# A change to a kernel

A Trainium2 kernel in raw Bass. Each change is traced through the code before it is run; then its result is given, and at the end why.

## The inputs

From the reference program:

~~~python
kernel_name = 'mk_seq_postln_d2_jaxref_r8_f1b02a'
~~~

The reference program's inputs, by name, type and shape:

~~~text
L0_attn_x: float32 [4, 1024, 128]
L0_attn_mask: int32 [4, 256]
L0_attn_Wq: float32 [128, 128]
L0_attn_bq: float32 [128]
L0_attn_Wk: float32 [128, 128]
L0_attn_bk: float32 [128]
L0_attn_Wv: float32 [128, 128]
L0_attn_bv: float32 [128]
L0_attn_Wo: float32 [128, 128]
L0_attn_bo: float32 [128]
L0_ffn_Wq: float32 [128, 2560]
L0_ffn_Wkv: float32 [128, 5120]
L0_ffn_Ws: float32 [128, 40]
L0_ffn_Wd: float32 [128, 40]
L0_ffn_Wo: float32 [64, 640]
L1_attn_Wq: float32 [128, 128]
L1_attn_bq: float32 [128]
L1_attn_Wk: float32 [128, 128]
L1_attn_bk: float32 [128]
L1_attn_Wv: float32 [128, 128]
L1_attn_bv: float32 [128]
L1_attn_Wo: float32 [128, 128]
L1_attn_bo: float32 [128]
L1_ffn_w_r: float32 [128, 1]
L1_ffn_b_r: float32 [1]
L1_ffn_W1: float32 [128, 512]
L1_ffn_b1: float32 [512]
L1_ffn_W2: float32 [512, 128]
L1_ffn_b2: float32 [128]
~~~

## The kernel

This version passes the check below. Parts that the changes do not touch are left out, as marked.

~~~python
import concourse.bass as bass
from concourse import mybir
from contextlib import ExitStack, nullcontext
F32 = mybir.dt.float32
F32R = mybir.dt.float32r
BF16 = mybir.dt.bfloat16
I32 = mybir.dt.int32
ALU = mybir.AluOpType
ACT = mybir.ActivationFunctionType
AX = mybir.AxisListType
P = 128
B, T, D = 4, 1024, 128
NT = T // P
HALF = 512
# ... lines 15 to 18 left out
class Steps:
    def __init__(self, eng, sem, base=0):
        self.eng, self.sem, self.base, self.n = eng, sem, base, 0
    def done(self, ins):
# ... lines 23 to 27 left out
    def settle_apart(self):
        self.settle()
        self.eng.sem_inc(self.sem, 1)
        self.n += 1
    def link(self, ins):
        self.done(ins)
        self.settle()
def layer_norm_parts(nc, st, y, out, stats, mv, rs, tmp):
    for half in range(2):
        for t in range(4 * half, 4 * half + 4):
            st.done(nc.vector.bn_stats(stats[:, t, :], y[:, t, :]))
        yield
    st.settle_apart()
    for t in range(NT):
        st.done(nc.vector.bn_aggr(mv[:, t, :], stats[:, t, :]))
# ... lines 43 to 54 left out
    for half in range(2):
        for t in range(4 * half, 4 * half + 4):
            st.done(nc.vector.tensor_scalar(out[:, t, :], y[:, t, :], mv[:, t, 0:1], rs[:, t:t + 1],
# ... lines 58 to 113 left out
class ExpertFront:
    NH, E, DH, TOP = 8, 5, 64, 3
    NG = 2 * NH
    HALF_W = 3 * DH // 2 * E
    GATE_STEPS = 2 + 4 + 2 * (E - 1) + 4 + 1 + 4
    HALVES = ((0, HALF), (HALF, T))
    def __init__(self, nc, ctx, signals, I, tag):
        NH, E, NG = self.NH, self.E, self.NG
        self.nc, self.I, self.tag = nc, I, tag
        held = lambda name, shape: ctx.enter_context(nc.sbuf_tensor(tag + name, shape, F32))
        self.picked, self.xT = held("picked", [P, 2, NT, NH * E]), held("xT", [P, T])
        self.base = self.end = nc.sbuf_base
        sb, sem = self.place, signals.names(tag)
        self.w = sb("w", [P, 2, 2, 2, self.HALF_W], F32R)
        self.raw_w = sb("raw_w", [P, 2, self.HALF_W])
        self.wg = sb("wg", [P, NG * E])
        self.xh, self.xl = sb("xh", [P, 2, T], F32R), sb("xl", [P, 2, T], F32R)
        self.gate = sb("gate", [P, NT, NG * E])
        self.g15 = sb("g15", [P, 2, NT, NH, 3, E])
        self.beats = sb("beats", [P, NT * NG, E, E], BF16)
        self.mask = sb("mask", [P, NT * NG, E])
        self.w_in, self.raw_in, self.w_high, self.w_low = map(sem, ("w_in", "raw_in", "w_high", "w_low"))
        self.w_kept, self.w_back = ([sem(f"{name}{par}") for par in range(2)] for name in ("w_kept", "w_back"))
        self.split_w = nc.dram_tensor(tag + "split_w", [NH, P, 2, 2, self.HALF_W], F32).ap()
        self.clear, self.x_high, self.x_low, self.steps = map(sem, ("clear", "x_high", "x_low", "steps"))
# ... lines 139 to 145 left out
    def load_gates(self, sp):
        at = self.NH * self.E
# ... lines 148 to 171 left out
    def low_weights(self, pool, n, par):
        pool.wait_ge(self.w_high, n + 1)
        self.nc.gpsimd.tensor_tensor(self.w[:, par, 1, :, :], self.raw_w[:, :, :], self.w[:, par, 0, :, :].bitcast(F32), ALU.subtract).then_inc(self.w_low, 1)
    def zero_beats(self):
        own = self.beats[:, :, :, :].rearrange("p c a b -> p c (a b)")[:, :, 0:self.E * self.E:self.E + 1]
        self.nc.gpsimd.memset(own, 0.0).then_inc(self.clear, 1)
    def exps(self, r, bank):
        return self.nc.scalar.activation(self.gate[:, 4 * r:4 * r + 4, :], bank[:, 0:4 * self.NG * self.E].rearrange("p (t c) -> p t c", t=4), ACT.Exp, scale=-1.0)
# ... lines 180 to 186 left out
    def gate_parts(self, dve, b, shares_done=None):
        nc, gate, beats, mask, picked = self.nc, self.gate, self.beats, self.mask, self.picked
        NH, E, NG, DH = self.NH, self.E, self.NG, self.DH
        st = Steps(dve, self.steps, self.GATE_STEPS * b)
        gb = gate[:, :, :]
        st.done(nc.vector.tensor_scalar(gb, gb, 1.0, None, ALU.add))
        yield
        st.settle_apart()
        for t in range(0, NT, 2):
            st.done(nc.vector.reciprocal(gb[:, t:t + 2, :], gb[:, t:t + 2, :]))
            yield
        st.settle()
        g = gb.rearrange("p t (g e) -> p (t g) e", e=E)
        for e in range(E):
            for lo, hi, op in ((0, e, ALU.is_ge), (e + 1, E, ALU.is_gt)):
                if lo < hi:
                    st.done(nc.vector.tensor_tensor(beats[:, :, e, lo:hi], g[:, :, lo:hi], g[:, :, e:e + 1].broadcast_to([P, NT * NG, hi - lo]), op))
                    yield
        st.settle()
        for c in range(0, NT * NG, NT * NG // 4):
            some = slice(c, c + NT * NG // 4)
            st.done(nc.vector.reduce_sum(mask[:, some, :], beats[:, some, :, :], AX.X))
            yield
        st.settle()
        st.done(nc.vector.tensor_scalar(mask[:, :, :], mask[:, :, :], float(self.TOP), None, ALU.is_lt))
# ... lines 212 to 216 left out
        st.done(nc.vector.tensor_copy(picked[:, b % 2, :, :], m[:, :, 1, :]))
        yield
        by_head = lambda a: a.rearrange("p t (h e) -> p t h e", e=E)
        gs, gd = by_head(gb[:, :, 0:NH * E]), by_head(gb[:, :, NH * E:])
        laid = self.g15[:, b % 2, :, :, :, :]
        for j in (1, 2):
            st.done(nc.vector.tensor_tensor(laid[:, :, :, j, :], gs, by_head(m[:, :, 0, :]), ALU.mult))
            yield
        st.done(nc.vector.scalar_tensor_tensor(laid[:, :, :, 0, :], gd, float(DH) ** -0.5, by_head(m[:, :, 1, :]), ALU.mult, ALU.mult))
        st.settle()
        assert st.n == self.GATE_STEPS, st.n
def linear_into(nc, x_dram, out, ps, ident, I, place, signals, front):
    ctx = ExitStack()
    with ctx:
        sb = lambda name, shape, dt=F32: ctx.enter_context(nc.sbuf_tensor("a_" + name, shape, dt))
        sem = signals.names("a_")
# ... lines 233 to 256 left out
        ident_in, qk_in, mask_in, v_in, o_in, ones_rdy, zeroed = map(sem, ("ident_in", "qk_in", "mask_in", "v_in", "o_in", "ones", "zeroed"))
        filled, used_act, used_dve = map(sem, ("filled", "used_act", "used_dve"))
        qk_rdy, apart_rdy, v_laid, scan_rdy, qs_rdy = map(sem, ("qk", "apart", "v_laid", "scan", "qs"))
        score_ps, masked, state_ps, state_rdy, num_ps = map(sem, ("score_ps", "masked", "state_ps", "state", "num_ps"))
        taken, masked_last = map(sem, ("taken", "masked_last"))
        share_rdy, vals_rdy, xb_rdy, moments, newton, normed = map(sem, ("share", "vals", "xb", "moments", "newton", "normed"))
# ... lines 263 to 298 left out
        def _(sp):
# ... lines 300 to 303 left out
            for dst, src in ((wq, "L0_attn_Wq"), (wk, "L0_attn_Wk")):
                sp.dma_start(dst[:, :], I[src]).then_inc(qk_in, 16)
            for dst, src in ((bq, "L0_attn_bq"), (bk, "L0_attn_bk")):
                sp.dma_start(dst[:, :], I[src].rearrange("(p o) -> p o", o=1)).then_inc(qk_in, 16)
            sp.dma_start(wv[:, :], I["L0_attn_Wv"]).then_inc(v_in, 16)
            sp.dma_start(bv_all[:, :], I["L0_attn_bv"].rearrange("(o n) -> o n", o=1).broadcast_to([P, D])).then_inc(v_in, 16)
            for dst, src in ((place_of, "place_of"), (later, "later"), (same, "same"), (heads, "heads")):
                sp.dma_start(dst[:, :], I[src]).then_inc(mask_in, 16)
# ... lines 312 to 320 left out
        def _(pool):
# ... lines 322 to 329 left out
            def inverse_roots(b):
# ... lines 331 to 339 left out
                st.done(nc.gpsimd.tensor_scalar(shift[:, :], shift[:, :], -1.0, None, ALU.mult))
# ... lines 341 to 365 left out
            for b in range(B):
                for c in range(NT):
# ... lines 368 to 378 left out
                    if c == 6 and b in (1, 2):
                        front.low_weights(pool, b - 1, b - 1)
# ... lines 381 to 387 left out
        def _(act):
            nc.scalar.preload_act_table(ACT.Exp)
            def piece(n, kind, b, half):
# ... lines 391 to 396 left out
                elif kind in ("q", "k"):
# ... lines 398 to 405 left out
                elif kind == "turn_k":
# ... lines 407 to 410 left out
                elif kind == "turn_next":
                    nc.scalar.copy(front.xT[:, cols], bank).then_inc(used_act, 1)
                elif kind == "gates":
# ... lines 414 to 417 left out
                elif kind == "turn_share":
                    nc.scalar.copy(share_rows[:, :], bank[:, 0:P]).then_inc(used_act, 1)
                elif kind == "spread":
# ... lines 421 to 469 left out
        def _(pe):
            def piece(n, kind, b, half):
# ... lines 472 to 481 left out
                elif kind in ("q", "k"):
# ... lines 483 to 486 left out
                elif kind == "v":
# ... lines 488 to 492 left out
                elif kind == "turn_k":
# ... lines 494 to 497 left out
                elif kind == "turn_next":
# ... lines 499 to 502 left out
                elif kind == "gates":
# ... lines 504 to 506 left out
                    for j in range(4):
                        t = 4 * half + j
                        last = nc.tensor.matmul(bank[:, j * front.NG * front.E:(j + 1) * front.NG * front.E], front.xT[:, t * P:(t + 1) * P], front.wg[:, :], start=True, stop=True)
                elif kind == "turn_share":
                    pe.wait_ge(share_rdy, b + 1)
                    last = nc.tensor.transpose(bank[:, 0:P], share[:, :], ident[:, :])
                elif kind == "spread":
# ... lines 514 to 516 left out
                elif kind == "den":
# ... lines 518 to 522 left out
                elif kind == "project":
# ... lines 524 to 530 left out
            def scores(n):
# ... lines 532 to 536 left out
                for g in range(NG):
                    if n and g < MASKED:
                        pe.wait_ge(masked, MASKED * (n - 1) + g + 1)
                    elif n:
# ... lines 541 to 593 left out
        def _(dve):
# ... lines 595 to 648 left out
            def moment_parts(b):
# ... lines 650 to 654 left out
                for t in range(NT):
                    st.done(nc.vector.bn_stats(stats[:, t, :], y[:, t, :]))
                yield
                st.settle()
                for t in range(NT):
                    st.done(nc.vector.bn_aggr(mv[:, t, :], stats[:, t, :]))
# ... lines 661 to 663 left out
                st.done(nc.vector.tensor_scalar(rs[:, :].bitcast(I32), tmp[:, 0, :].bitcast(I32), -0.5, float(0x5F3759DF), ALU.mult, ALU.add))
# ... lines 665 to 722 left out
def switch_attention(nc, x, kept, ps, ident, I, place, signals, past, front, lead, recips, with_max, tag):
    NH, E, DH, TOP = 8, 5, 64, 3
    ED = E * DH
    U = 2 * NT
    HD2 = DH // 2
    HALF_W = 3 * HD2 * E
    NG = 2 * NH
    HALVES = ((0, HALF), (HALF, T))
    SPLIT = ((0, 0), (1, 0), (0, 1))
    ctx = ExitStack()
    with ctx:
        sb = lambda name, shape, dt=F32: ctx.enter_context(nc.sbuf_tensor(tag + name, shape, dt))
        sem = signals.names(tag)
        out = x
        ready = front is not None
        if not ready:
            front = ExpertFront(nc, ctx, signals, I, tag)
        sb("front", [P, (front.end - front.base) // 4])
        w, wg, xh, xl, g15, picked, xT = front.w, front.wg, front.xh, front.xl, front.g15, front.picked, front.xT
        gated = sb("gated", [P, 2, 2, HALF_W])
        assert lead is None or lead.needs <= nc.sbuf_base
        tok = sb("tok", [P, 4, 3, NT, DH])
        kk = sb("kk", [P, 2, 2, 2, HALF], F32R)
        qq = sb("qq", [P, 2, 2, HALF], F32R)
        probs = sb("probs", [P, 4, T])
        psum = sb("psum", [P, 2, T])
        acc = sb("acc", [P, HALF])
        z = [sb("z0", [P, NT, E, DH]), None]
        assert lead is None or lead.needs_later <= nc.sbuf_base
        z[1] = sb("z1", [P, NT, E, DH])
        wo = sb("wo", [P, 3, D])
        ones = sb("ones", [P, P])
        o = sb("o", [P, NT, DH])
        sums = o[:, 0:4, :].rearrange("p t d -> p (t d)")
        share = sb("share", [P, NT, E, DH])
        zT = sb("zT", [P, 3, HALF])
        yT = zT[:, 0, :]
        y = xT[:, :].rearrange("p (t c) -> p t c", t=NT)
        stats, mv, rs, tmp = sb("stats", [P, NT, 6]), sb("mv", [P, NT, 2]), sb("rs", [P, NT]), sb("tmp", [P, 2, NT])
        shift = sb("shift", [P, NT])
        if with_max:
            mx, neg_max = sb("mx", [P, NT]), sb("neg_max", [1, T])
            max_ps, max_rdy, neg_ps, neg_rdy = map(sem, ("max_ps", "max", "neg_ps", "neg"))
# ... lines 766 to 772 stand in the diff
        sum_sb, sumT_ps = map(sem, ("sum_sb", "sumT_ps"))
        acc_sb, sum_ps, recip_rdy, accT_ps, o_rdy = map(sem, ("acc_sb", "sum_ps", "recip_rdy", "accT_ps", "o_rdy"))
        share_rdy, zT_ps, zT_sb, y_rdy = map(sem, ("share_rdy", "zT_ps", "zT_sb", "y_rdy"))
        z_rdy = [sem("z_rdy0"), sem("z_rdy1")]
        norm_steps = sem("norm_steps")
        moments, newton, normed, z_last = map(sem, ("moments", "newton", "normed", "z_last"))
        proj_b = [ps[:, 0, :], ps[:, 1, :], ps[:, 6, :], ps[:, 7, :]]
        turn_b, acc_b = ps[:, 2, :], ps[:, 3, :]
        last_b = [ps[:, 2 + k, :] for k in range(6)] + [ps[:, k, :] for k in range(4)]
        sum_b = ps[:, 1, 0:2 * P]
        score_b = [ps[:, i:i + 2, :].rearrange("p a n -> p (a n)") for i in (4, 6)]
        MULT0, TOK0, EXP0, PV0, PSUM0, SUM0 = 2, 2, 2, 4, NT - 1, 2
        ACC0 = ACCT0 = SUMT0 = O0 = SHARE0 = Z0 = ZT0 = 1
        SHARES = NT * E
        MOMENT_STEPS, NEWTON_STEPS = 2 * NT + 2, 14
        GATE_STEPS = front.GATE_STEPS
        OUT_STEPS = 10
        Z_COPIES = 8
        WAYS = len(proj_b)
        def picked_of(b, h):
            return picked[:, b % 2, :, h * E:(h + 1) * E]
        def batches(eng, body):
            for b in range(B):
                body(b, b == 0, b == B - 1)
        def run_periods(eng, period):
            def batch(b, first, last):
                for h in range(NH):
                    period(b * NH + h, b, h, h % 2,
                           before=(b - 1, NH - 1) if h == 0 else (b, h - 1),
                           ahead=(h + 2) % NH,
                           start=first and h == 0,
                           has_next=not (last and h == NH - 1),
                           projecting=not (last and h >= NH - 2),
                           splitting=not (last and h + 3 >= NH),
                           slots=slots_of(b, h, first, last),
# ... lines 808 to 827 left out
        def _(sp):
            if kept is not None:
                sp.dma_start(kept[:, :, :], x[:, :, :]).then_inc(x_kept, 16)
            if not ready:
# ... lines 832 to 834 left out
            for e in range(E):
# ... lines 836 to 843 left out
            def batch(b, first, last):
                for h in range(NH):
# ... lines 846 to 850 left out
                    if NH <= n + 3 < B * NH:
                        sp.wait_ge(proj_ps, U * (n + 2))
# ... lines 853 to 859 left out
            if lead is not None:
                sp.wait_ge(proj_ps, U * B * NH)
                sp.wait_ge(tok_rdy, TOK0 + NT * B * NH)
# ... lines 863 to 865 left out
        def _(pool):
            if past is not None:
                past.clear(pool)
            pool.sem_inc(psum_rdy, PSUM0)
            for half in range(2):
                pool.sem_inc(z_rdy[half], Z0)
            nc.gpsimd.memset(ones[:, :], 1.0).then_inc(clear, 1)
            if not ready:
# ... lines 874 to 877 left out
                    pool.wait_ge(sum_ps, SUM0 + n - 1)
                    prev = probs[:, 0, :]
                else:
                    pool.wait_ge(psum_rdy, PSUM0 + (NT - 1) * n + i - 1)
                    prev = psum[:, par, :]
                nc.gpsimd.tensor_tensor(psum[:, par, :], prev, probs[:, i % 4, :], ALU.add).then_inc(psum_rdy, 1)
            def add_share(half, n, b, h):
                pool.wait_ge(share_rdy, SHARE0 + SHARES * n + SHARES // 2 * (half + 1))
                if h == 0:
                    pool.sem_inc(z_rdy[half], 1)
                    return
                pool.wait_ge(z_rdy[half], Z0 + n)
                some = slice(half * (NT // 2), (half + 1) * (NT // 2))
                zf, sf = (a.rearrange("p t e d -> p (t e d)") for a in (z[b % 2][:, some, :, :], share[:, some, :, :]))
                nc.gpsimd.tensor_tensor(zf, zf, sf, ALU.add).then_inc(z_rdy[half], 1)
            def period(n, b, h, par, before, ahead, start, has_next, projecting, splitting, slots, norm_last, gates_next):
                for i in range(1, NT):
                    add_probs(n, par, i)
                    if i == 3 and norm_last and h == 6:
                        inverse_roots(b - 1)
                    if i == 1 and n >= 2:
                        add_share(1, n - 2, *((b, h - 2) if h >= 2 else (b - 1, NH - 2 + h)))
                    if i == 5 and n + 3 < NH:
                        front.low_weights(pool, n + 3, 1 - par)
                    if i == 7 and not start:
                        add_share(0, n - 1, *before)
            def inverse_roots(b):
                pool.wait_ge(moments, MOMENT_STEPS * (b + 1))
                st = Steps(pool, newton, NEWTON_STEPS * b)
                var, half_step = tmp[:, 0, :], tmp[:, 1, :]
                for _ in range(3):
                    st.link(nc.gpsimd.tensor_tensor(half_step, rs[:, :], rs[:, :], ALU.mult))
                    st.link(nc.gpsimd.tensor_tensor(half_step, half_step, var, ALU.mult))
                    st.link(nc.gpsimd.tensor_scalar(half_step, half_step, -0.5, 1.5, ALU.mult, ALU.add))
                    st.link(nc.gpsimd.tensor_tensor(rs[:, :], half_step, rs[:, :], ALU.mult))
# ... lines 913 to 920 stand in the diff
                pool.wait_ge(proj_ps, U * B * NH)
                pool.wait_ge(tok_rdy, TOK0 + NT * B * NH)
                lead.values(pool)
                pool.wait_ge(pv_done, PV0 + NT * B * NH)
        @block.scalar
        def _(act):
            nc.scalar.preload_act_table(ACT.Exp)
            act.sem_inc(exp_rdy, EXP0)
            act.sem_inc(acc_sb, ACC0)
            act.sem_inc(share_rdy, SHARE0)
            def high_weights(n, par):
                if not (isinstance(n, int) and n < 2):
                    act.wait_ge(proj_ps, U * (n - 1))
                front.high_weights(act, n, par)
            def turned_x(b, r):
                act.wait_ge(xT_ps, 2 * b + r + 1)
                if r == 0 and not (isinstance(b, int) and b == 0):
                    act.wait_ge(x_low, 2 * b)
                    act.wait_ge(normed, NT * max(b - 2, 0))
                lo, hi = HALVES[r]
                nc.scalar.copy(xT[:, lo:hi], turn_b).then_inc(xT_sb, 1)
            def gate_exps(b, r):
                act.wait_ge(gate_ps, 2 * b + r + 1)
                if not (isinstance(b, int) and b == 0):
                    act.wait_ge(steps, GATE_STEPS * b)
                front.exps(r, turn_b).then_inc(gate_exp, 1)
            def split_x(b):
                act.wait_ge(xT_sb, 2 * b + 2)
                if b >= 2:
                    act.wait_ge(proj_ps, U * NH * (b - 1))
                front.split_high(b)
            def copy_keys(n, par):
                act.wait_ge(turn_ps, 2 * n + 1)
                nc.scalar.copy(kk[:, par, 0, 0, :], turn_b).then_inc(high_rdy, 1)
            def copy_queries(n, par):
# ... lines 956 to 961 left out
            def gated_share(n, b, h, ts):
# ... lines 963 to 968 left out
                for t in ts:
                    dst = z[b % 2][:, t, :, :] if h == 0 else share[:, t, :, :]
                    for e in range(E):
                        nc.scalar.activation(dst[:, e, :], o[:, t, :], ACT.Copy, scale=picked[:, b % 2, t, h * E + e:h * E + e + 1]).then_inc(share_rdy, 1)
# ... lines 973 to 996 left out
            def copy_slot(slots, name):
                if name in slots:
# ... lines 999 to 1001 left out
                    elif k < 2:
# ... lines 1003 to 1028 left out
            if ready:
                act.sem_inc(xT_sb, 2)
                act.sem_inc(gate_exp, 2)
# ... lines 1032 to 1052 left out
                nc.scalar.copy(last_y(half), last_b[6 + half]).then_inc(zT_sb, 1)
        @block.tensor
        def _(pe):
            pe.sem_inc(pv_done, PV0)
            pe.sem_inc(sum_ps, SUM0)
            pe.sem_inc(sumT_ps, SUMT0)
            pe.sem_inc(accT_ps, ACCT0)
            pe.sem_inc(zT_ps, ZT0)
            def prepare(b, k):
                r = k % 2
                if k == 2:
                    pe.wait_ge(xT_sb, 2 * b + 2)
                    pe.wait_ge(w_in, 16 * 2)
                for j in range(4):
                    t = 4 * r + j
                    if k < 2:
                        last = nc.tensor.transpose(turn_b[:, j * P:(j + 1) * P], x[:, b * NT + t, :], ident[:, :])
                    else:
                        last = nc.tensor.matmul(turn_b[:, j * NG * E:(j + 1) * NG * E], xT[:, t * P:(t + 1) * P], wg[:, :], start=True, stop=True)
                last.then_inc(xT_ps if k < 2 else gate_ps, 1)
            def prepared(b, k):
                pe.wait_ge(xT_sb if k < 2 else gate_exp, 2 * b + k % 2 + 1)
            def project(n, par, t, x_of, new_x):
                if t == 0:
                    front.weights_ready(pe, n)
                if t % 4 == 0 and new_x:
                    pe.wait_ge(x_low, 2 * x_of + t // 4 + 1)
                for j in range(2):
                    u = 2 * t + j
                    pe.wait_ge(mult, MULT0 + max(U * n + u - WAYS + 1, 0))
                    if t == 2 and j == 1 and n >= 3:
                        pe.wait_ge(sum_sb, n - 2)
                    if u % WAYS >= 2 and n >= 2:
                        pe.wait_ge(exp_rdy, EXP0 + NT * (n - 2) + t - 1)
                    for i, (a, part) in enumerate(((xh, 0), (xl, 0), (xh, 1))):
# ... lines 1088 to 1094 stand in the diff
            def turn_queries(n):
                pe.wait_ge(k_low, n + 1)
                turn(n, 0)
            def turn(n, j):
                for p in range(NT // 2):
                    last = nc.tensor.transpose(turn_b[:, p * P:(p + 1) * P], tok[:, n % 4, j, 2 * p:2 * p + 2, :].rearrange("p a d -> p (a d)"), ident[:, :])
                last.then_inc(turn_ps, 1)
            def scores(n, par, i, has_next):
                if i == 0:
                    pe.wait_ge(q_low, n + 1)
                    pe.wait_ge(swapped[par], 32 * (n // 2 + 1))
                if i % 2 or i == 0 and with_max:
                    pe.wait_ge(mult, MULT0 + min(U * (n + 2) + 4 * (i // 2 + 1), U * B * NH))
                if i == 0:
                    if with_max:
                        query_max(n, par, has_next)
                pe.wait_ge(exp_rdy, EXP0 + NT * n + i - 1)
                for c, (k_part, q_part) in enumerate(SPLIT):
                    for side, (lo, hi) in enumerate(HALVES):
                        rows = slice(DH * side, DH * side + DH)
                        last = nc.tensor.matmul(score_b[i % 2][:, lo:hi], kk[rows, par, k_part, (side + i) % 2, i // 2 * P:(i // 2 + 1) * P], qq[rows, par, q_part, :],
                                                start=(c == 0), stop=(c == 2 and not with_max))
                if with_max:
                    for lo, hi in HALVES:
                        last = nc.tensor.matmul(score_b[i % 2][:, lo:hi], ones[0:1, :], neg_max[:, lo:hi], start=False, stop=True)
                last.then_inc(score_ps, 1)
            def query_max(n, par, has_next):
                pe.wait_ge(exp_rdy, EXP0 + NT * n)
                for qt in range(NT):
                    if qt >= 2:
                        pe.wait_ge(max_rdy, NT * n + qt - 1)
                    rows = slice(DH * (qt // 4), DH * (qt // 4) + DH)
                    for side, (lo, hi) in enumerate(HALVES):
                        for c, (k_part, q_part) in enumerate(SPLIT):
                            last = nc.tensor.matmul(score_b[qt % 2][:, lo:hi], qq[rows, par, q_part, qt % 4 * P:(qt % 4 + 1) * P], kk[rows, par, k_part, side, :],
# ... lines 1130 to 1141 left out
            def products(n, par, i):
# ... lines 1143 to 1145 left out
                for half, (lo, hi) in enumerate(HALVES):
                    last = nc.tensor.matmul(acc_b[DH * half:DH * half + DH, :], tok[:, n % 4, 2, i, :], probs[:, i % 4, lo:hi], start=(i == 0), stop=(i == NT - 1))
                last.then_inc(pv_done, 1)
            def sum_probs(n, par):
                pe.wait_ge(psum_rdy, PSUM0 + (NT - 1) * (n + 1))
                pe.wait_ge(mult, MULT0 + min(U * (n + 3) + 4, U * B * NH))
# ... lines 1152 to 1165 left out
            def project_out_step(b, k):
                half, kind = k // 5, k % 5
                if k == 0:
                    for part in range(2):
                        pe.wait_ge(z_rdy[part], Z0 + NH * (b + 1))
# ... lines 1171 to 1175 left out
                elif kind == 3:
                    pe.wait_ge(wo_in, 16 * E)
# ... lines 1178 to 1188 left out
            def slot(slots, name, n):
                if name in slots:
# ... lines 1191 to 1194 left out
                    elif kind == "prepare":
# ... lines 1196 to 1207 left out
            def period(n, b, h, par, before, ahead, start, has_next, projecting, splitting, slots, norm_last, gates_next):
                for p in range(NT // 2):
# ... lines 1210 to 1235 left out
                    for k in lead_pieces(n, p):
                        if k == 0:
                            pe.wait_ge(mult, MULT0 + U * B * NH)
                            pe.wait_ge(normed, NT)
                        lead.multiply(pe, k)
            if ready:
                pe.sem_inc(xT_ps, 2)
                pe.sem_inc(gate_ps, 2)
# ... lines 1244 to 1258 left out
            turn_sums(last_n)
            turn_acc(last_n)
            if lead is not None:
                pe.wait_ge(wo_in, 16 * E)
                return
            pe.wait_ge(o_rdy, O0 + B * NH)
            pe.wait_ge(mult, MULT0 + U * B * NH)
            pe.wait_ge(exp_rdy, EXP0 + NT * B * NH)
            pe.wait_ge(wo_in, 16 * E)
            for k in range(6):
                half, c = k // 3, k % 3
                n_rows = min(P, ED - c * P)
                if c == 0:
                    pe.wait_ge(z_last, ED // DH * 4 * (half + 1))
                for j in range(4):
                    flat = z[(B - 1) % 2][:, 4 * half + j, :, :].rearrange("p e d -> p (e d)")
                    last = nc.tensor.transpose(last_b[k][0:n_rows, j * P:(j + 1) * P], flat[:, c * P:c * P + n_rows], ident[:, :])
                last.then_inc(zT_ps, 1)
            for half in range(2):
                pe.wait_ge(zT_sb, Z_COPIES * (B - 1) + 3 * half + 3)
                for c in range(3):
                    n_rows = min(P, ED - c * P)
                    last = nc.tensor.matmul(last_b[6 + half], wo[0:n_rows, c, :], last_z(half)[0:n_rows, c, :], start=(c == 0), stop=(c == 2))
                last.then_inc(zT_ps, 1)
            for half in range(2):
                pe.wait_ge(zT_sb, Z_COPIES * (B - 1) + 7 + half)
                for j in range(4):
                    last = nc.tensor.transpose(last_b[8 + half][:, j * P:(j + 1) * P], last_y(half)[:, j * P:(j + 1) * P], ident[:, :])
                last.then_inc(zT_ps, 1)
        @block.vector
        def _(dve):
            dve.sem_inc(mult, MULT0)
            dve.sem_inc(tok_rdy, TOK0)
            dve.sem_inc(o_rdy, O0)
            def gate_parts(b):
# ... lines 1294 to 1300 stand in the diff
                g = g15[:, b % 2, t, h, :, :]
                shape = lambda a: a.rearrange("p (j d e) -> p j d e", j=3, e=E)
                nc.vector.tensor_tensor(shape(gated[:, t % 2, j, :]), shape(proj_b[u % WAYS][:, 0:HALF_W]),
                                        g.unsqueeze(2).broadcast_to([P, 3, HD2, E]), ALU.mult).then_inc(mult, 1)
            def low_keys(n):
                dve.wait_ge(high_rdy, 2 * n + 1)
                nc.vector.tensor_tensor(kk[:, n % 2, 1, 0, :], turn_b, kk[:, n % 2, 0, 0, :].bitcast(F32), ALU.subtract).then_inc(k_low, 1)
            def low_queries(n):
                dve.wait_ge(high_rdy, 2 * n + 2)
                nc.vector.tensor_tensor(qq[:, n % 2, 1, :], turn_b, qq[:, n % 2, 0, :].bitcast(F32), ALU.subtract).then_inc(q_low, 1)
            def sum_experts(n, t):
                dve.wait_ge(mult, MULT0 + U * n + 2 * t + 2)
                if t == 0:
                    dve.wait_ge(pv_done, PV0 + NT * max(n - 3, 0))
                nc.vector.tensor_reduce(tok[:, n % 4, :, t, :].rearrange("p j (f d) -> p f j d", f=2), gated[:, t % 2, :, :].rearrange("p f (j d e) -> p f j d e", j=3, e=E), AX.X, ALU.add).then_inc(tok_rdy, 1)
            def reciprocals(n):
                dve.wait_ge(sumT_ps, SUMT0 + n + 1)
                nc.vector.reciprocal(recips[:, bass.ds(n * NT, NT)].rearrange("p (j m) -> p j m", j=4), turn_b[:, 0:2 * P].rearrange("p (m j c) -> p j m c", m=2, j=4)[:, :, :, 0]).then_inc(recip_rdy, 1)
            def add_residual(b, half):
                dve.wait_ge(zT_ps, ZT0 + OUT_STEPS * b + 5 * half + 5)
                if half == 0:
                    dve.wait_ge(normed, NT * b)
                some = slice(4 * half, 4 * half + 4)
                nc.vector.tensor_tensor(y[:, some, :], turn_b.rearrange("p (t c) -> p t c", t=4), x[:, b * NT + 4 * half:b * NT + 4 * half + 4, :], ALU.add).then_inc(y_rdy, 1)
            def finish_slot(slots, name):
                if name in slots:
                    kind, b, k = slots[name]
                    if kind == "out" and k % 5 == 4:
                        add_residual(b, k // 5)
            def normalize(n):
                dve.wait_ge(accT_ps, ACCT0 + n + 1)
                dve.wait_ge(recip_rdy, n + 1)
                dve.wait_ge(share_rdy, SHARE0 + SHARES * n)
                nc.vector.tensor_tensor(o[:, :, :].rearrange("p (j f) d -> p f j d", f=2), turn_b.rearrange("p (j f d) -> p f j d", j=4, f=2),
                                        recips[:, bass.ds(n * NT, NT)].rearrange("p (f j) -> p f j", f=2).unsqueeze(3).broadcast_to([P, 2, 4, DH]), ALU.mult).then_inc(o_rdy, 1)
            def moment_parts(b):
# ... lines 1337 to 1341 left out
                for half in range(2):
                    for t in range(4 * half, 4 * half + 4):
                        st.done(nc.vector.bn_stats(stats[:, t, :], y[:, t, :]))
                    yield
                st.settle()
                for t in range(NT):
                    st.done(nc.vector.bn_aggr(mv[:, t, :], stats[:, t, :]))
# ... lines 1349 to 1351 left out
                st.done(nc.vector.tensor_scalar(rs[:, :].bitcast(I32), tmp[:, 0, :].bitcast(I32), -0.5, float(0x5F3759DF), ALU.mult, ALU.add))
                assert st.n == MOMENT_STEPS, st.n
                yield
            def last_shares(n):
# ... lines 1356 to 1359 left out
                for t in range(NT):
                    for e in range(E):
                        nc.vector.scalar_tensor_tensor(z[b % 2][:, t, e, :], o[:, t, :], picked[:, b % 2, t, h * E + e:h * E + e + 1], z[b % 2][:, t, e, :], ALU.mult, ALU.add).then_inc(z_last, 1)
# ... lines 1363 to 1380 left out
            def period(n, b, h, par, before, ahead, start, has_next, projecting, splitting, slots, norm_last, gates_next):
# ... lines 1382 to 1385 left out
                for p in range(NT // 2):
# ... lines 1387 to 1392 left out
                        for t in steps:
                            for j in range(2):
                                gate_part(n + 2, b + 1 if h >= NH - 2 else b, ahead, t, j)
                    if p == 0 and has_next:
                        low_keys(n + 1)
                    if p == 0 and with_max:
                        max_rows(n)
                    if p == 1 and not start:
                        reciprocals(n - 1)
                    if p >= 2:
                        finish_slot(slots, f"{p}A")
                        finish_slot(slots, f"{p - 1}B")
                    if projecting:
                        for t in steps:
                            sum_experts(n + 2, t)
                    if gates_next and h == 1 and p == 2:
                        front.split_low(dve, b + 1)
                    if gates_next and (2 <= h <= 5 or h == 1 and p == 3):
                        next(waiting["gates"], None)
                        if h < 4:
                            next(waiting["gates"], None)
                    if norm_last and h == 5:
                        next(waiting["norm"])
                    for k in lead_pieces(n, p):
                        lead.take(dve, k)
                if gates_next and h == 5:
                    for _ in waiting["gates"]:
                        pass
            waiting = {}
            dve.wait_ge(clear, 2)
            if not ready:
                front.split_low(dve, 0)
                for _ in gate_parts(0):
                    pass
            for n in range(2):
# ... lines 1428 to 1434 stand in the diff
            last_n = B * NH - 1
            reciprocals(last_n)
            normalize(last_n)
            last_shares(last_n)
            if lead is None:
                last_norm(B - 1)
    return ExpertTail(nc=nc, x=x, out=out, ident=ident, z=z[(B - 1) % 2], zT=zT, wo=wo, y=y, norm_tiles=(stats, mv, rs, tmp),
                      o_rdy=o_rdy, z_last=z_last, normed=normed, newton=newton, norm_steps=norm_steps,
                      counts={"o": O0 + B * NH, "z": SHARES, "normed": NT * (B - 1), "newton": NEWTON_STEPS * (B - 1)},
                      rows=[min(P, ED - c * P) for c in range(3)])
def rotary_attention(nc, x, out, ps, ident, I, place, signals, tag):
    G = 4
    NG = H // G
    STEPS = G // 2 * NT
    BS = NG * STEPS
    NP = H // 2
    Z_PIECES = [(kind, half) for half in range(2) for kind in ("turn_out", "project_out")]
    X_PIECES = ([("turn_x", 0), ("turn_x", 1)] + [(kind, half) for kinds in (("q", "q_sw"), ("k", "k_sw")) for half in range(2) for kind in kinds]
                + [("v", 0), ("v", 1)])
    NZ, NX = len(Z_PIECES), len(X_PIECES)
    TURN = 4
    Z_AT, NORM_AT, X_AT = 5, 9, 14
    with_max = True
    ctx = ExitStack()
    with ctx:
        sb = lambda name, shape, dt=F32: ctx.enter_context(nc.sbuf_tensor(tag + name, shape, dt))
        sem = signals.names(tag)
        wq, wk, wv, wo, wq_sw, wk_sw = (sb(n, [P, D]) for n in ("wq", "wk", "wv", "wo", "wq_sw", "wk_sw"))
        rows = sb("rows", [1, 6, D])
        b_col = sb("b_col", [P, 4])
        b_all = sb("b_all", [P, 2, D])
        cos, sin = sb("cos", [P, T]), sb("sin", [P, T])
        ones = sb("ones", [1, P])
        xs, xT, xb = sb("xs", [P, NT, D]), sb("xT", [P, T]), sb("xb", [P, NT, D])
        rot, part = sb("rot", [P, HALF]), sb("part", [P, HALF])
# ... lines 1470 to 1481 left out
        if with_max:
            mx, neg_max = sb("mx", [P, 2, NT]), sb("neg_max", [1, 2, T])
            max_ps, max_rdy, neg_ps, neg_rdy = map(sem, ("max_ps", "max", "neg_ps", "neg"))
        w_in, swapped, clear, bias_ps, bias_sb = map(sem, ("w_in", "swapped", "clear", "bias_ps", "bias_sb"))
        x_in, filled, used, rope_steps = map(sem, ("x_in", "filled", "used", "rope_steps"))
        xb_rdy, vg_rdy, laid_out, laid_first = map(sem, ("xb_rdy", "vg_rdy", "laid_out", "laid_first"))
        staged = [sem("staged0"), sem("staged1")]
        score_ps, exp_rdy, pv_done, acc_sb, accT_ps, recip_rdy, ao_rdy, norm_steps = map(sem, ("score_ps", "exp", "pv", "acc_sb", "accT_ps", "recip_rdy", "ao_rdy", "norm_steps"))
# ... lines 1490 to 1519 left out
        def _(sp):
            sp.sem_inc(laid_out, ONE)
            sp.dma_start(xs[:, :, :], x[:, 0:NT, :]).then_inc(x_in, 16)
            for dst, src in ((wq, "L1_attn_Wq"), (wk, "L1_attn_Wk"), (wv, "L1_attn_Wv"), (wo, "L1_attn_Wo"), (cos, "cos"), (sin, "sin")):
                sp.dma_start(dst[:, :], I[src]).then_inc(w_in, 16)
# ... lines 1525 to 1557 left out
        def _(pool):
            pool.sem_inc(vg_rdy, ONE)
            nc.gpsimd.memset(ones[:, :], 1.0).then_inc(clear, 1)
            pool.wait_ge(w_in, W_IN)
            for src, dst in ((wq[:, :], wq_sw[:, :]), (wk[:, :], wk_sw[:, :]), (rows[:, 0, :], rows[:, 4, :]), (rows[:, 1, :], rows[:, 5, :])):
                s2, d2 = src.rearrange("p (n two) -> p n two", two=2), dst.rearrange("p (n two) -> p n two", two=2)
# ... lines 1564 to 1585 left out
        def _(act):
            act.sem_inc(exp_rdy, ONE)
# ... lines 1588 to 1596 left out
        def _(pe):
            pe.sem_inc(score_ps, ONE + SC)
            pe.sem_inc(pv_done, ONE + VC)
# ... lines 1600 to 1608 left out
            def piece(index, kind, half, b):
# ... lines 1610 to 1624 left out
                for j in range(4):
# ... lines 1626 to 1628 left out
                    elif kind == "turn_out":
                        last = nc.tensor.transpose(cols, ao[:, t, :], ident[:, :])
                    elif kind == "v":
                        last = nc.tensor.matmul(cols, xT[:, t * P:(t + 1) * P], wv[:, :], start=True, stop=True)
                    elif kind == "project_out":
# ... lines 1634 to 1693 left out
            pe.sem_inc(filled, NZ)
            def batch(b, first, last):
                at = pieces(b, first, last)
                for i in range(BS):
# ... lines 1698 to 1700 left out
                    elif not first:
# ... lines 1702 to 1712 left out
        def _(dve):
            dve.sem_inc(acc_sb, ONE)
            dve.sem_inc(ao_rdy, ONE)
            dve.sem_inc(norm_steps, ONE)
# ... lines 1717 to 1722 left out
            def piece(index, kind, half, b):
# ... lines 1724 to 1729 left out
                elif kind == "turn_out":
                    nc.vector.tensor_copy(aoT[:, cols], bank).then_inc(used, 1)
                elif kind == "v":
                    nc.vector.tensor_tensor(v[:, bass.ds(b * NT + 4 * half, 4), :], tiles, b_all[:, 0, :].unsqueeze(1).broadcast_to([P, 4, D]), ALU.add).then_inc(used, 1)
                elif kind == "project_out":
# ... lines 1735 to 1737 left out
                elif kind in ("q", "k"):
# ... lines 1739 to 1742 left out
                else:
                    j = ("q_sw", "k_sw").index(kind)
                    st = Steps(dve, rope_steps, ROPE_STEPS * b + 10 * j + 5 * half)
                    nc.vector.scalar_tensor_tensor(part[:, :], bank, b_col[:, 2 + j:3 + j], sin[:, cols], ALU.add, ALU.mult).then_inc(used, 1)
                    dve.wait_ge(used, index + 1)
                    st.link(nc.vector.tensor_tensor(rot[:, :], rot[:, :], part[:, :], ALU.add))
                    st.link(nc.vector.tensor_copy(split[:, 2 * j, cols], rot[:, :]))
                    st.link(nc.vector.tensor_tensor(split[:, 2 * j + 1, cols], rot[:, :], split[:, 2 * j, cols].bitcast(F32), ALU.subtract))
                    dve.sem_inc(rope_steps, 2)
# ... lines 1752 to 1781 left out
            dve.sem_inc(used, NZ)
# ... lines 1783 to 1838 left out
class RotaryLead:
# ... lines 1840 to 1845 left out
    def __init__(self, nc, signals, x, ps, ident, I, tag):
# ... lines 1847 to 1849 left out
        sem, sb = signals.names(tag), self.place
# ... lines 1851 to 1856 left out
        self.rot, self.part = sb("rot", [P, HALF]), sb("part", [P, HALF])
# ... lines 1858 to 1868 left out
        self.q_in, self.k_in, self.v_in, self.clear = map(sem, ("q_in", "k_in", "v_in", "clear"))
        self.filled, self.used, self.rope_steps = map(sem, ("filled", "used", "rope_steps"))
        self.vg_rdy, self.laid_out, self.laid_first = map(sem, ("vg_rdy", "laid_out", "laid_first"))
# ... lines 1872 to 1879 left out
    def load(self, sp):
        sp.sem_inc(self.laid_out, ONE)
        I, b_col, b_all = self.I, self.b_col, self.b_all
        def column(dst, src, rdy):
            sp.dma_start(dst, I[src].rearrange("(p o) -> p o", o=1)).then_inc(rdy, 16)
# ... lines 1885 to 1908 left out
    def stage(self, sp, b, g):
        G, par = self.G, g % 2
        for j, dst in ((1, self.keys), (0, self.queries)):
            sp.dma_start(dst[:, par, :].bitcast(F32), self.heads[bass.ds(b, 1), j, g * G:g * G + G, :, :, :].rearrange("b h c d t -> (b h c d) t")).then_inc(self.staged[par], 16)
# ... lines 1913 to 1934 left out
    def take(self, dve, k):
        kind, half = self.PIECES[k]
        bank, nc, cols = self.bank, self.nc, slice(half * HALF, (half + 1) * HALF)
        rot, part, split, b_col = self.rot, self.part, self.split, self.b_col
# ... lines 1939 to 1941 left out
        elif kind == "v":
# ... lines 1943 to 1945 left out
        elif kind in ("q", "k"):
            j = "qk".index(kind)
            nc.vector.scalar_tensor_tensor(rot[:, :], bank, b_col[:, j:j + 1], self.cos[:, cols], ALU.add, ALU.mult).then_inc(self.used, 1)
        else:
            j = ("q_sw", "k_sw").index(kind)
            st = Steps(dve, self.rope_steps, 10 * j + 5 * half)
            nc.vector.scalar_tensor_tensor(part[:, :], bank, b_col[:, 2 + j:3 + j], self.sin[:, cols], ALU.add, ALU.mult).then_inc(self.used, 1)
            dve.wait_ge(self.used, k + 1)
            st.link(nc.vector.tensor_tensor(rot[:, :], rot[:, :], part[:, :], ALU.add))
            st.link(nc.vector.tensor_copy(split[:, 2 * j, cols], rot[:, :]))
            st.link(nc.vector.tensor_tensor(split[:, 2 * j + 1, cols], rot[:, :], split[:, 2 * j, cols].bitcast(F32), ALU.subtract))
            dve.sem_inc(self.rope_steps, 2)
    def values(self, pool):
        nc, vg = self.nc, self.vg[0]
        pool.sem_inc(self.vg_rdy, ONE)
# ... lines 1961 to 1967 left out
def rotary_led(nc, x, ps, ident, place, signals, lead, tail, ahead, recips, flag, tag):
    G = 4
    NG = H // G
# ... lines 1971 to 1982 left out
    with ctx:
        sb = lead.place
        sem = signals.names(tag)
        wq, wk, wv, wo, wq_sw, wk_sw = lead.wq, lead.wk, lead.wv, lead.wo, lead.wq_sw, lead.wk_sw
        b_col, b_all, cos, sin, xT, rot, part = lead.b_col, lead.b_all, lead.cos, lead.sin, lead.xT, lead.rot, lead.part
# ... lines 1988 to 2001 left out
        score_ps, exp_rdy, pv_done, acc_sb, accT_ps, recip_rdy, ao_rdy, norm_steps = map(sem, ("score_ps", "exp", "pv", "acc_sb", "accT_ps", "recip_rdy", "ao_rdy", "norm_steps"))
# ... lines 2003 to 2066 left out
        def _(act):
            act.sem_inc(exp_rdy, ONE)
# ... lines 2069 to 2075 left out
        def _(pe):
            pe.sem_inc(score_ps, ONE + SC)
            pe.sem_inc(pv_done, ONE + STEPS)
            def piece(index, kind, half, b, turned=0):
# ... lines 2080 to 2092 left out
                for j in range(4):
# ... lines 2094 to 2096 left out
                    elif kind == "turn_out":
                        last = nc.tensor.transpose(cols, ao[:, t, :], ident[:, :])
                    elif kind == "v":
                        last = nc.tensor.matmul(cols, xT[:, t * P:(t + 1) * P], wv[:, :], start=True, stop=True)
                    elif kind == "project_out":
# ... lines 2102 to 2167 left out
        def _(dve):
            dve.sem_inc(acc_sb, ONE)
            dve.sem_inc(ao_rdy, ONE)
            dve.sem_inc(norm_steps, ONE)
            def piece(index, kind, half, b):
# ... lines 2173 to 2178 left out
                elif kind == "turn_x":
                    nc.vector.tensor_copy(xT[:, cols], bank).then_inc(used, 1)
                elif kind == "turn_out":
                    nc.vector.tensor_copy(aoT[:, cols], bank).then_inc(used, 1)
                elif kind == "v":
                    nc.vector.tensor_tensor(v[:, bass.ds(b * NT + 4 * half, 4), :], tiles, b_all[:, 0, :].unsqueeze(1).broadcast_to([P, 4, D]), ALU.add).then_inc(used, 1)
                elif kind == "project_out":
# ... lines 2186 to 2188 left out
                elif kind in ("q", "k"):
# ... lines 2190 to 2193 left out
                else:
                    j = ("q_sw", "k_sw").index(kind)
                    st = Steps(dve, rope_steps, ROPE_STEPS * b + 10 * j + 5 * half)
                    nc.vector.scalar_tensor_tensor(part[:, :], bank, b_col[:, 2 + j:3 + j], sin[:, cols], ALU.add, ALU.mult).then_inc(used, 1)
                    dve.wait_ge(used, index + 1)
                    st.link(nc.vector.tensor_tensor(rot[:, :], rot[:, :], part[:, :], ALU.add))
                    st.link(nc.vector.tensor_copy(split[:, 2 * j, cols], rot[:, :]))
                    st.link(nc.vector.tensor_tensor(split[:, 2 * j + 1, cols], rot[:, :], split[:, 2 * j, cols].bitcast(F32), ALU.subtract))
                    dve.sem_inc(rope_steps, 2)
# ... lines 2203 to 2252 left out
class DepthWeights:
    def __init__(self, sb, sem):
# ... lines 2255 to 2257 left out
        self.r_in, self.w1_in, self.w2_in, self.b2_in = map(sem, ("r_in", "w1_in", "w2_in", "b2_in"))
# ... lines 2259 to 2265 left out
def depth_lead(nc, x, out_dram, ps, ident, I, place, signals, past, weights, kept_from, spared, tag):
# ... lines 2267 to 2270 left out
    with ctx:
        sb = lambda name, shape, dt=F32: ctx.enter_context(nc.sbuf_tensor(tag + name, shape, dt))
        sem = signals.names(tag)
# ... lines 2274 to 2286 left out
        turned, xT_sb, row_ps, row_sb, col_ps, col_sb = map(sem, ("turned", "xT_sb", "row_ps", "row_sb", "col_ps", "col_sb"))
        hid_ps, hid_sb, blk_ps = map(sem, ("hid_ps", "hid_sb", "blk_ps"))
        counts, chosen, scaled, kept_rdy, y_rdy = map(sem, ("counts", "chosen", "scaled", "kept", "y"))
        moments, newton, normed, norm_steps = map(sem, ("moments", "newton", "normed", "norm_steps"))
# ... lines 2291 to 2312 left out
        def _(pool):
# ... lines 2314 to 2326 left out
            def inverse_roots(b):
# ... lines 2328 to 2336 left out
                st.done(nc.gpsimd.tensor_scalar(shift[:, :], shift[:, :], -1.0, None, ALU.mult))
# ... lines 2338 to 2459 left out
        def _(dve, left=iter(())):
# ... lines 2461 to 2490 left out
            def moment_stats(b, st, half):
# ... lines 2492 to 2494 left out
                for t in range(4 * half, 4 * half + 4):
                    st.done(nc.vector.bn_stats(stats[:, t, :], y[:, b % 2, t, :]))
            def moment_guess(b, st):
# ... lines 2498 to 2501 left out
                for t in range(NT):
                    st.done(nc.vector.bn_aggr(mv[:, t, :], stats[:, t, :]))
                st.settle()
                st.link(nc.vector.tensor_scalar(tmp[:, 0, :], mv[:, :, 1], LN_EPS, None, ALU.add))
                st.done(nc.vector.tensor_scalar(rs[:, :].bitcast(I32), tmp[:, 0, :].bitcast(I32), -0.5, float(0x5F3759DF), ALU.mult, ALU.add))
                assert st.n == MOMENT_STEPS, st.n
            def last_norm(b):
# ... lines 2509 to 2518 left out
                for t in range(NT // 2):
                    st.done(nc.vector.tensor_scalar(yo[:, b % 2, t, :], y[:, b % 2, t, :], mv[:, t, 0:1], rs[:, t:t + 1], ALU.subtract, ALU.mult))
# ... lines 2521 to 2538 left out
    sem = signals.names("redo_")
# ... lines 2540 to 2718 left out
~~~

## The check

Each version is built for the chip and then run in the instruction-level simulator with its race detector on. The run must end, and the outputs must be finite and agree with the reference within bounds. A version can fail by a data race, a semaphore race, a deadlock, NaN or inf, wrong values, a read of memory that it has not written, or a refusal by the build. The simulator fills memory that was never written with NaN and refuses most reads of bytes that still belong to an earlier tile.

## Change 1, to the kernel above

~~~diff
--- before.py
+++ after.py
@@ -766,7 +766,7 @@
         w_in, w_low, clear, x_low, steps = front.w_in, front.w_low, front.clear, front.x_low, front.steps
         wo_in, x_kept = sem("wo_in"), sem("x_kept")
         xT_ps, xT_sb, gate_ps, gate_exp = map(sem, ("xT_ps", "xT_sb", "gate_ps", "gate_exp"))
-        proj_ps, mult, tok_rdy = map(sem, ("proj_ps", "mult", "tok_rdy"))
+        proj_ps, mult, tok_rdy, tok_side, side_step = map(sem, ("proj_ps", "mult", "tok_rdy", "tok_side", "side_step"))
         turn_ps, high_rdy, k_low, q_low = map(sem, ("turn_ps", "high", "k_low", "q_low"))
         swapped = [sem("swapped0"), sem("swapped1")]
         score_ps, exp_rdy, pv_done, psum_rdy = map(sem, ("score_ps", "exp", "pv", "psum_rdy"))
@@ -913,8 +913,22 @@
                 st.link(nc.gpsimd.tensor_tensor(shift[:, :], mv[:, :, 0], rs[:, :], ALU.mult))
                 st.done(nc.gpsimd.tensor_scalar(shift[:, :], shift[:, :], -1.0, None, ALU.mult))
                 assert st.n == NEWTON_STEPS, st.n
-            for n in range(2 if ready else 0, 3):
+            def sum_aside(n, t):
+                pool.wait_ge(mult, MULT0 + U * n + 2 * t + 2)
+                dst = tok[:, n % 4, :, t, :].rearrange("p j (f d) -> p f j d", f=2)
+                part = gated[:, t % 2, :, :].rearrange("p f (j d e) -> p f j d e", j=3, e=E)
+                done = (E - 2) * (NT // 2 * n + t // 2)
+                nc.gpsimd.tensor_tensor(dst, part[:, :, :, :, 0], part[:, :, :, :, 1], ALU.add).then_inc(side_step, 1)
+                for e in range(2, E):
+                    pool.wait_ge(side_step, done + e - 1)
+                    nc.gpsimd.tensor_tensor(dst, dst, part[:, :, :, :, e], ALU.add).then_inc(side_step if e < E - 1 else tok_side, 1)
+            for n in range(0 if not ready else 2, 2):
                 front.low_weights(pool, n, n % 2)
+            for n in range(2):
+                for t in range(1, NT, 2):
+                    sum_aside(n, t)
+                if n == 0:
+                    front.low_weights(pool, 2, 0)
             run_periods(pool, period)
             add_share(1, B * NH - 2, B - 1, NH - 2)
             if lead is not None:
@@ -1088,7 +1102,7 @@
                         last = nc.tensor.matmul(proj_b[u % WAYS][:, 0:HALF_W], a[:, x_of % 2, t * P:(t + 1) * P], w[:, par, part, j, :], start=(i == 0), stop=(i == 2))
                     last.then_inc(proj_ps, 1)
             def turn_keys(n):
-                pe.wait_ge(tok_rdy, TOK0 + NT * (n + 1))
+                pe.wait_ge(tok_rdy, TOK0 + NT * max(n + 1, 2))
                 pe.wait_ge(q_low, n)
                 pe.wait_ge(o_rdy, O0 + max(n - 2, 0))
                 turn(n, 1)
@@ -1294,7 +1308,12 @@
                 dve.wait_ge(gate_exp, 2 * b + 2)
                 return front.gate_parts(dve, b, (share_rdy, SHARE0 + SHARES * NH * (b - 1)) if b >= 2 else None)
             def gate_part(n, b, h, t, j):
-                if j == 0:
+                if j == 0 and n < 2:
+                    if t % 2:
+                        dve.wait_ge(tok_side, NT // 2 * n + t // 2)
+                    else:
+                        dve.wait_ge(tok_rdy, TOK0 + NT // 2 * n + t // 2)
+                elif j == 0:
                     dve.wait_ge(tok_rdy, TOK0 + NT * n + t - 1)
                 u = 2 * t + j
                 dve.wait_ge(proj_ps, U * n + u + 1)
@@ -1428,7 +1447,10 @@
                 for t in range(NT):
                     for j in range(2):
                         gate_part(n, 0, n, t, j)
-                    sum_experts(n, t)
+                    if t % 2 == 0:
+                        sum_experts(n, t)
+            dve.wait_ge(tok_side, NT)
+            dve.sem_inc(tok_rdy, NT)
             low_keys(0)
             low_queries(0)
             run_periods(dve, period)
~~~

### Trace

1. Hunks in order.
 - Semaphores: two new names, `tok_side` and `side_step`, come from the same `map(sem, ...)`.
 - Pool: adds `sum_aside`, which reads `gated[:, t % 2]`, writes `tok[:, n % 4, :, t, :]`, and increments `side_step` and `tok_side`. `low_weights(pool, 2, 0)` now stands between the side sums of n=0 and those of n=1.
 - PE: the `turn_keys` threshold on `tok_rdy` becomes `NT * max(n + 1, 2)`.
 - DVE `gate_part`: new guards on `gated` for n < 2.
 - DVE opening loop: sums only even t, then waits `tok_side >= NT` and does `sem_inc(tok_rdy, NT)`.

2. Constants: NT=8, U=16, E=5, MULT0=2, TOK0=2, HALF_W=480. `gated` is [P,2,2,480], so slot 0 serves even t and slot 1 odd t. In the opening, Pool owns the sums from slot 1 and DVE those from slot 0.

3. Are the Pool operands legal? `dst` is [P,2,3,32] with element steps 32, 512, 1. `part[..., e]` is [P,2,3,32] with steps 480, 160, 5. That is a partition dim and three free dims, all F32 in SBUF. The unchanged `tensor_tensor` call in `gate_part` takes the broadcast operand [P,3,32,5] with steps 5, 0, 1, also three free dims that do not merge. Pool touches no PSUM here. The last index e is at most 4, inside the row of 480. The operands are legal.

4. Does Pool read `gated` only after DVE wrote it? It waits `mult >= MULT0 + U * n + 2 * t + 2`. For (0,1) that is 6, which is four gate parts (t=0 and t=1, both j). For (0,7) it is 18, for (1,7) it is 34, all 32 gate parts. `mult` is incremented by the DVE products themselves, so the wait stands on completion.

5. The accumulation chain inside `sum_aside`: `done` = 3*(4n + t//2).
 - (0,1): done=0. The first add raises `side_step` to 1. e=2 waits 1 and raises to 2, e=3 waits 2 and raises to 3, and e=4 waits 3 and raises `tok_side` to 1.
 - (0,3): done=3, so its waits are 4, 5, 6.
 - (1,7): done=21, waits 22, 23, 24.
 Each in-place add thus waits for the previous one. Every threshold equals all increments issued so far, so no other increment can stand in. The five experts are each added once. Rounding order may differ from the reduction, but only by fp32 rounding.

6. Can DVE overwrite slot 1 while Pool still reads it? For odd t the wait is `NT // 2 * n + t // 2`. (0,1) needs 0 and is the first use. (0,3) needs 1, the side sum of t=1. (1,1) needs 4, the sum of (0,7). (1,7) needs 7, the sum of (1,5). For n=2, t=1, the preceding `dve.wait_ge(tok_side, NT)` has already required 8. The reader that matters is covered on every trip.

7. Slot 0: for even t the wait is `TOK0 + NT // 2 * n + t // 2`. (0,2) needs 3, one DVE reduction. (1,0) needs 6, four reductions, the last being (0,6). (1,6) needs 9, through (1,4). These waits stand before the explicit increment in the DVE stream, so only reductions meet them.

8. The sharp place: `dve.sem_inc(tok_rdy, NT)` is sequencer work, and the Trainium skill's PSUM page says such an increment does not mean that earlier engine work completed. Could `tok_rdy` reach 17 while reduction (1,6) still reads slot 0? As a sum, 17 is also 2+7+8, but here the increment stands behind the wait for `tok_side` at 8, and Pool's last side sum waited `mult >= 34`, from a gate part that DVE issues after reduction (1,6). `gate_part(2, t=0)` waits TOK0+16-1 = 17 and writes slot 0. Before it, DVE also executes `low_keys(0)`, which waits `high_rdy >= 1`. That comes from the ACT copy after `turn_ps`, and PE issues that turn only after `tok_rdy >= 18`. Eighteen needs all eight reductions and the eight added ones. So (1,6) is finished before that gate part.

9. `turn_keys(0)` used to wait 10. Under the new count 10 would be made of even tiles alone, and `max(n + 1, 2)` gives 18 for n=0 and for n=1. For n=2 it is 26, and totals line up: 2 + 8 reductions + 8 added = 18, then eight per period. The final `TOK0 + NT * B * NH` keeps its meaning. Pool's writes to `tok` reach PE through `tok_side`, the DVE wait, and the DVE increment placed after it.

10. Other accesses to `tok`: slots 0 and 1 are first written here. The DVE reduction at t=0 waits only PV0 for n < 3, the initial value, so Pool lacks no guard that DVE had. Reuse at n=4 waits `pv_done` for n=1 products, and those follow the turns. Values stay ordered.

11. Does the weight order hold? The first loop is `range(0 if not ready else 2, 2)`: n=0,1 when not ready, none when ready. `low_weights(2, 0)` writes `w[:, 0, 1]`, read by project(0). It waits `w_high >= 3`, and ACT's `high_weights` for 2 waits `proj_ps >= 16`, all of project(0). So the overwrite stays safe.

12. Can the new Pool order close a cycle? The sums of n=0 need only project(0) and the DVE gate parts. DVE (0,3) needs the side sum of (0,1), which Pool reaches after weights 0 and 1. Those need only loads and ACT. The n=1 sums now come after `w_high >= 3`, and `turn_keys(0)` comes after the n=1 sums. If ACT issued `copy_keys(0)` before `high_weights(2)`, a cycle would appear; if PE issued `turn_keys(0)` before project(1), another would. Both opening sequences are in left-out lines, so neither can be decided. The printed DVE opening finishes both n before `low_keys(0)`, which fits projecting both first.

13. Neighbours on Pool: `run_periods` starts with `add_probs`, which needs the exponentials of period 0. These depend on turned keys that already required the side sums, so there is no backward wait. Consecutive Pool instructions use the same partition range, and dependent adds have semaphore waits besides. Two extra semaphores per call cannot be totalled from the printed lines.

14. Weighing: the counts, both `gated` guards, the `tok_rdy` total and the operands all close. The riskiest access is the write of `gated` slot 0 at n=2, t=0, closed by `low_keys(0)` behind PE's `tok_rdy >= 18`. What remains is a hang through the hidden opening order on ACT or PE, possible but not shown. The forecast is a pass.

Verdict before the run: it passes the check (chance of passing: 77 in 100).

### Result

The version passed the check. It also gave the right result on a Trainium2 chip.

## Why change 1 passed

A near version deadlocked:

~~~text
DeadlockException: Deadlock detected!
simulate(): machine quiescent with 52 timeline(s) still parked — deadlock:
  core 0 I-18501: parked on SemWait { wait: SyncWait { sync_type: semaphore, id: 165, ant_name: Some("b_tok_side"), wait_mode: sem_ge_imm, wait_value: Some(1), wait_reg: None }, receive_overhead_ns: 11 }
  core 0 I-2666: parked on SemWait { wait: SyncWait { sync_type: semaphore, id: 169, ant_name: Some("b_k_low"), wait_mode: sem_ge_imm, wait_value: Some(1), wait_reg: None }, receive_overhead_ns: 0 }
[cut]
~~~

From that version to this one:

~~~diff
--- before.py
+++ after.py
@@ -923,9 +923,11 @@
                     pool.wait_ge(side_step, done + e - 1)
                     nc.gpsimd.tensor_tensor(dst, dst, part[:, :, :, :, e], ALU.add).then_inc(side_step if e < E - 1 else tok_side, 1)
-            for n in range(2 if ready else 0, 3):
+            for n in range(0 if not ready else 2, 2):
                 front.low_weights(pool, n, n % 2)
             for n in range(2):
                 for t in range(1, NT, 2):
                     sum_aside(n, t)
+                if n == 0:
+                    front.low_weights(pool, 2, 0)
             run_periods(pool, period)
             add_share(1, B * NH - 2, B - 1, NH - 2)
~~~

The easiest place to break is where Pool runs `front.low_weights(pool, 2, 0)`. It first waits `self.w_high` at 3. ACT's `high_weights(2)` waits `proj_ps` at U * 1 = 16, so all of project(0) must be done.

The near version ran `range(2 if ready else 0, 3)` before any side sum. On DVE, `gate_part(0, 0, 0, 3, 0)` waits `tok_side` at 1. At that point six gate parts are done, so `mult` is 2 + 6 = 8. PE's wait `MULT0 + max(U * n + u - WAYS + 1, 0)` lets u = 9 through and stops u = 10, which needs 9. So `proj_ps` can reach at most 10, short of 16. Pool waits for ACT, ACT for PE, PE for DVE, and DVE for Pool.

The message names `b_tok_side` with value 1, which is exactly that DVE wait. The `b_k_low` wait is likely downstream.

Now `if n == 0: front.low_weights(pool, 2, 0)` stands after the four side sums of n = 0. Those let DVE finish n = 0 and PE finish project(0), so `proj_ps` reaches 16. The rule comes from the code's waits; the message confirms the blocked one.

The trace in hindsight. The forecast was right. Steps 11 and 12 decided it: the weights of n = 2 need all of project(0), while the side sums of n = 0 need only weights 0 and 1. The trace did not recount how far PE gets if that call stands earlier, which is 10 of 16.

Step 10 is false in "Reuse at n=4 waits `pv_done` for n=1 products". The wait is PV0 + 8 * 1 = 12, four initial counts plus the eight products of n = 0, the former user of slot 0.

Step 12 left the opening orders of ACT and PE open because those lines are left out. The pass shows they close no cycle. It also settles the unformed semaphore total of step 13, since the build went through.

To carry over. When work that frees a buffer is moved to another engine, check every wait standing before it in that engine's program: none may need progress that the freed buffer itself allows. Here, count how far PE gets before DVE blocks and compare it with ACT's threshold.
